# A change to a kernel

A Trainium2 kernel in raw Bass. Each change is traced through the code before it is run; then its result is given, and at the end why.

## The inputs

From the reference program:

~~~python
kernel_name = 'mk_macaron_d1_jaxref_r4_1d1b89'
~~~

The reference program's inputs, by name, type and shape:

~~~text
L0_attn_x: float32 [4, 1024, 256]
L0_attn_Wq: float32 [256, 256]
L0_attn_Wk: float32 [256, 256]
L0_attn_Wv: float32 [256, 256]
L0_attn_Wa: float32 [256, 512]
L0_attn_Wg: float32 [256, 256]
L0_attn_Wo: float32 [256, 256]
L0_attn_ln1_scale: float32 [256]
L0_attn_ln1_bias: float32 [256]
L0_attn_W1: float32 [256, 1024]
L0_attn_b1: float32 [1024]
L0_attn_W2: float32 [1024, 256]
L0_attn_b2: float32 [256]
L0_attn_ln2_scale: float32 [256]
L0_attn_ln2_bias: float32 [256]
L0_ffn_gate_w: float32 [256, 8]
L0_ffn_gate_b: float32 [8]
L0_ffn_w1: float32 [8, 256, 1024]
L0_ffn_b1: float32 [8, 1024]
L0_ffn_w2: float32 [8, 1024, 256]
L0_ffn_b2: float32 [8, 256]
~~~

## The kernel

This version passes the check below. Parts that the changes do not touch are left out, as marked.

~~~python
from contextlib import ExitStack
import concourse.bass as bass
from concourse import mybir
F32 = mybir.dt.float32
F32R = mybir.dt.float32r
BF16 = mybir.dt.bfloat16
I32 = mybir.dt.int32
ALU = mybir.AluOpType
ACT = mybir.ActivationFunctionType
AX = mybir.AxisListType.X
P = 128
BATCH, SEQ, D, F = 4, 1024, 256, 1024
N = BATCH * SEQ
NE, CAP = 8, 160
SLOTS = NE * CAP
KD, KF = D // P, F // P
NT = N // P
BT = 512
JT = BT // P
NB = N // BT
XB = 2
RB = 4
ST = SLOTS // P
BATCHES = (range(0, 2), range(2, 5), range(5, ST))
GE = 4
NG = NE // GE
GT = GE * CAP // P
GS = GE * CAP
QT = 2
QW = QT * P
RE, IM, KK, VV, GG, QQ = range(6)
NPR = 6
WE = KD * F + KF * D
# ... lines 34 to 38 left out
BIG = 8192.0
STEPS = (
# ... lines 41 to 47 stand in the diff
    (-2, "next_turn", 1), (-1, "up", 3), (1, "project", 1), (-1, "mix_norm", 1), (-1, "gelu", 3),
    (0, "tangent", 1), (-1, "split", 2), (-2, "logits", 1), (-1, "split", 3), (0, "phase", 0), (0, "gate", 0),
    (-1, "mix_turn", 1), (0, "rounding", 0), (-1, "down", 0), (1, "read", 1), (1, "project", 2),
    (0, "turns", 0), (1, "fold", 1), (-1, "out_stats", 0), (0, "turned_back", 0), (-1, "mix_split", 1),
# ... lines 52 to 58 stand in the diff
    (-2, "gelu", 7), (-1, "wo", 0), (-1, "load_quarter", 0), (-2, "split", 7), (-1, "mix_stats", 0),
    (-2, "down", 1), (-2, "out_stats", 1), (-1, "mix_norm", 0), (-1, "mix_turn", 0), (-1, "load_quarter", 1),
    (-1, "mix_split", 0), (-1, "up", 0), (-1, "gelu", 0), (-2, "out_norm", 1), (-1, "wo", 1), (-1, "up", 1),
    (-1, "gelu", 1), (-1, "split", 0), (-1, "mix_stats", 1), (-1, "up", 2), (-1, "up", 3), (-1, "split", 1),
    (-1, "gelu", 2), (-1, "split", 2), (-1, "mix_norm", 1), (-1, "gelu", 3), (-2, "next_norm", 1),
    (-1, "mix_turn", 1), (-1, "down", 0), (-1, "split", 3), (-1, "mix_split", 1), (-2, "next_turn", 1),
# ... lines 65 to 70 left out
class Chain:
    def __init__(self, eng, sem):
        self.eng, self.sem, self.base, self.n = eng, sem, 0, 0
# ... lines 74 to 77 left out
    def after(self, n=None):
        n = self.n if n is None else n
        self.eng.wait_ge(self.sem, self.base + n)
    def link(self, ins):
        self.step(ins)
        self.after()
# ... lines 84 to 87 left out
        self.par = c % 2
        self.turn = i + c // 2
# ... lines 90 to 103 left out
def norm_rows(nc, out, x, mean, rstd):
    return nc.vector.tensor_scalar(out, x, mean, rstd, ALU.subtract, ALU.mult)
def macaron_kernel(nc, x, wq, wk, wv, wa, wg, wo, ln1_s, ln1_b, w1, b1, w2, b2, ln2_s, ln2_b,
                   gate_w, gate_b, ew1, eb1, ew2, eb2, out):
    x_mid = nc.dram_tensor("x_mid", [N, D], F32, kind="Internal").ap()
    z_mid = nc.dram_tensor("z_mid", [N, D], F32, kind="Internal").ap()
    xf = x.rearrange("b s d -> (b s) d")
    outf = out.rearrange("b s d -> (b s) d")
    ctx = ExitStack()
    with ctx:
        def sb(name, shape, dt, c=ctx):
            return c.enter_context(nc.sbuf_tensor(name, shape, dt))
        cst = dict(
            ident=sb("ident", [P, P], F32), ident_r=sb("ident_r", [P, P], F32R),
            iota_p=sb("iota_p", [P, P], F32),
            before=sb("before", [P, P], F32),
# ... lines 120 to 126 left out
            gate_w=sb("gate_w_sb", [P, KD, NE], F32), gate_b=sb("gate_b_sb", [P, NE], F32),
            eb=sb("eb", [NE * KF, P], F32), eb2r=sb("eb2r", [NE * KD, P], F32),
            b1t=sb("b1t", [P, NE * KF], F32), b2t=sb("b2t", [P, NE * KD], F32),
# ... lines 130 to 135 stand in the diff
        w1_h, w1_l = sb("w1_h", [P, KD, F], F32R), sb("w1_l", [P, KD, F], F32R)
        w2_h, w2_l = sb("w2_h", [P, KF, D], F32R), sb("w2_l", [P, KF, D], F32R)
        ring0 = sb("ring0", [P, WE], F32)
        dense = dict(w_in_h=w_in_h, w_in_l=w_in_l, wo_h=wo_h, wo_l=wo_l, w1_h=w1_h, w1_l=w1_l,
# ... lines 140 to 151 stand in the diff
        sems = ctx.enter_context(Semaphores(nc))
        def sb(name, shape, dt):
            return ctx.enter_context(nc.sbuf_tensor(f"{name}_{turn}", shape, dt))
        def sem(name):
            return sems.new(f"{name}_{turn}")
        ring = [ring0] + [sb(f"ring{s}", [P, WE], F32) for s in range(1, GE)]
        xg = sb("xg", [P, ST, D], F32)
# ... lines 159 to 162 left out
        xo = sb("xo", [P, GT, D], F32)
        hot = sb("hot", [P, NT, P], BF16)
# ... lines 165 to 169 left out
        run = sb("run", [P, NE, NT], F32)
# ... lines 171 to 175 left out
        gate = sb("gate", [P, ST], F32)
        ids = [sb(f"ids{k}", [P, ST], F32) for k in range(3)]
        idx_g, idx_s = sb("idx_g", [P, ST], I32), sb("idx_s", [P, ST], I32)
        st = sb("st", [P, ST, 6], F32)
        mv = sb("mv", [P, ST, 2], F32)
        spare = sb("spare_v", [P, 1], F32)
# ... lines 182 to 193 stand in the diff
        raw_done = sem("raw_done")
        dve = sem("dve")
        gps = sem("gps")
        var_ready, rstd_ready, xn_ready = sem("var_ready"), sem("rstd_ready"), sem("xn_ready")
# ... lines 198 to 202 left out
        xg_in = [sem(f"xg_in{a}") for a in range(ST)]
# ... lines 204 to 208 left out
        otp_ready, xo_ready = sem("otp_ready"), sem("xo_ready")
        scattered = [sem(f"scattered{k}") for k in range(GT)]
# ... lines 211 to 256 left out
        def raw_view(n):
            shape = pieces[n][1].shape
            return xc[n % RB][:].rearrange("p a b -> p (a b)")[:, 0:shape[1] * shape[2]].rearrange(
                "p (k n) -> p k n", k=shape[1])
        @block.sync
        def _(sp):
            if first:
                sp.dma_start(cst["gate_w"][:], gate_w.rearrange("(k p) e -> p k e", p=P)).then_inc(gp_in, 16)
# ... lines 265 to 273 stand in the diff
                s = e % GE
                if e >= GE:
                    sp.wait_ge(down_ready, KD * (e - GE + 1))
                sp.dma_start(w1_of(s), ew1[e].rearrange("(k p) f -> p k f", p=P)).then_inc(w_in[s], 16)
# ... lines 278 to 289 stand in the diff
            if first:
                def put(t, pattern, base=0, rows=0):
                    own.step(nc.gpsimd.iota(t, pattern=pattern, base=base, channel_multiplier=rows,
                                            allow_small_or_imprecise_dtypes=True))
                own.step(nc.gpsimd.memset(cst["ident"][:], 0.0))
# ... lines 295 to 305 left out
                put(cst["tok_p"][:], [[0, 1]], rows=1)
                own.after()
                own.step(nc.gpsimd.affine_select(out=cst["ident"][:], in_=cst["ident"][:], compare_op=ALU.not_equal,
                                                 fill=1.0, base=0, pattern=[[-1, P]], channel_multiplier=1))
                own.step(nc.gpsimd.affine_select(out=cst["before"][:], in_=cst["before"][:], compare_op=ALU.is_gt,
                                                 fill=0.0, base=0, pattern=[[1, P]], channel_multiplier=-1))
# ... lines 312 to 324 stand in the diff
                        out=xg[:, a, :], out_offset=None, in_=src,
                        in_offset=bass.IndirectOffsetOnAxis(ap=idx_g[:, a:a + 1], axis=0)).then_inc(xg_in[a], 16)
            def gathered_rstd(n):
                c = slice(BATCHES[n][0], BATCHES[n][-1] + 1)
                pool.wait_ge(gvar_ready, n + 1)
                own.link(nc.gpsimd.tensor_tensor(rs[:, c], mv[:, c, 1], cst["eps_in"][:, c], ALU.add))
                nc.gpsimd.tensor_tensor(rs[:, c], rs[:, c], cst["minus_half"][:, c], ALU.pow).then_inc(grstd_ready, 1)
# ... lines 332 to 347 stand in the diff
            V = nc.vector
            if first:
                v.wait_ge(made, 1)
                own.link(V.tensor_copy(cst["ident_r"][:], cst["ident"][:]))
                v.wait_ge(bt_ready, 1)
                own.step(V.tensor_copy(cst["b1t"][:], bank[4][:, 0:NE * KF]))
                V.tensor_copy(cst["b2t"][:], bank[4][:, NE * KF:NE * (KF + KD)]).then_inc(bt_done, 1)
                def row_stats(n):
                    js = range(n % 2 * JT, (n % 2 + 1) * JT)
                    v.wait_ge(x_in[n % RB], 16 * (n // RB) + 16)
                    if n >= 2:
                        v.wait_ge(xn_ready, n - 1)
# ... lines 360 to 362 left out
                    for j in js:
                        ins = V.bn_aggr(mv[:, j, :], st[:, j, :])
                        if j < js[-1]:
                            own.step(ins)
                    ins.then_inc(var_ready, 1)
# ... lines 368 to 373 stand in the diff
                    ins.then_inc(xn_ready, 1)
                def row_logits(n):
                    v.wait_ge(lg_ready, n + 1)
                    lg = bank[2 + n % 2][:, 0:JT * NE].rearrange("p (j e) -> p j e", e=NE)
                    gb = cst["gate_b"][:].unsqueeze(1).to_broadcast([P, JT, NE])
                    V.tensor_tensor(cst["logits"][:, n * JT:(n + 1) * JT, :], lg, gb, ALU.add).then_inc(lg_done, 1)
# ... lines 380 to 386 left out
                v.wait_ge(lg_done, NB)
# ... lines 388 to 433 left out
            V.tensor_tensor(hot[:], cst["iota_p"][:].unsqueeze(1).to_broadcast([P, NT, P]),
                            row_f[:].unsqueeze(2).to_broadcast([P, NT, P]), ALU.is_equal).then_inc(hot_ready, 1)
# ... lines 436 to 446 left out
            for n, tiles in enumerate(BATCHES):
# ... lines 448 to 458 left out
                for a in tiles:
                    if a >= XB:
                        v.wait_ge(gtp_ready, a - XB + 1)
                    norm_rows(nc, xn[:, a % XB, :], xg[:, a, :], mv[:, a, 0:1],
                              rs[:, a:a + 1]).then_inc(gxn_ready, 1)
            for n, (_, hi, lo) in enumerate(pieces):
                v.wait_ge(raw_in[n % RB], 16 * (n // RB + 1))
                V.tensor_copy(hi, raw_view(n)).then_inc(raw_hi, 1)
# ... lines 467 to 482 stand in the diff
            act.wait_ge(shifted, 1)
            S.activation(r8[2], r8[0], ACT.Exp).then_inc(exped, 1)
            def turn_in(a):
                act.wait_ge(gtp_ready, a + 1)
                S.activation(xdt[:, :, a * P:(a + 1) * P],
                             bank[6 + a % 2][:, 0:KD * P].rearrange("p (k n) -> p k n", k=KD),
                             ACT.Copy).then_inc(xdt_ready, 1)
            def up(e):
# ... lines 491 to 507 left out
        def _(pe):
            T = nc.tensor
            ident = cst["ident"]
            if first:
                pe.wait_ge(made, 1)
                pe.wait_ge(gp_in, 64)
                T.transpose(bank[4][:, 0:NE * KF], cst["eb"][:], ident[0:NE * KF, 0:NE * KF])
                T.transpose(bank[4][:, NE * KF:NE * (KF + KD)], cst["eb2r"][:],
                            ident[0:NE * KD, 0:NE * KD]).then_inc(bt_ready, 1)
                pe.wait_ge(bt_done, 1)
                def row_turn(n):
                    pe.wait_ge(xn_ready, n + 1)
# ... lines 520 to 543 left out
            T.matmul(bank[3][:, NT * NE:2 * NT * NE], cst["ones"][:], m2, start=True, stop=True).then_inc(count_ready, 1)
# ... lines 545 to 557 left out
            def up(e):
# ... lines 559 to 571 left out
            def down(e):
# ... lines 573 to 576 left out
                for d in range(KD):
                    for m in range(KF):
                        ins = T.matmul(bank[4 + d][:, 0:CAP], w2_of(e % GE)[:, m, d * P:(d + 1) * P],
                                       hid[:, e % 2, m, :], start=m == 0, stop=m == KF - 1)
                    ins.then_inc(down_ready, 1)
# ... lines 582 to 588 stand in the diff
                for d in range(KD):
                    ins = T.transpose(bank[6 + a % 2][:, d * P:(d + 1) * P], eot[:, d, c], ident[:])
                ins.then_inc(otp_ready, 1)
            do = dict(turn_in=turn_in, up=up, down=down, turn_out=turn_out)
            for name, n in expert_steps():
                do[name](n)
def attention(nc, x_mid, z_mid, outf, bank, cst, dense, ring0, ew1, ew2, b1, b2, ln1_s, ln1_b, ln2_s, ln2_b):
    with ExitStack() as ctx:
        sems = ctx.enter_context(Semaphores(nc))
        def sb(name, shape, dt=F32):
            return ctx.enter_context(nc.sbuf_tensor(name, shape, dt))
        def sem(name):
            return sems.new(name)
# ... lines 602 to 608 stand in the diff
        qg = [sb(f"qg{k}", [P, KD, BT]) for k in range(2)]
# ... lines 610 to 616 stand in the diff
        yt_h = [sb(f"yt_h{k}", [P, KD, QW], F32R) for k in range(2)]
# ... lines 618 to 620 left out
        xo = sb("xq", [P, QT, D])
# ... lines 622 to 634 stand in the diff
        proj = bank[0:2]
        upb = bank[2:4]
# ... lines 637 to 648 stand in the diff
        squares, m2_ready, rho, signed = sem("squares"), sem("m2_ready"), sem("rho"), sem("signed")
        den_done, t_done = sem("den_done"), sem("t_done")
        turns, phi, rounded, frac, trig = sem("turns"), sem("phi"), sem("rounded"), sem("frac"), sem("trig")
        half_ready, ygf, ygh, yg_done = sem("half_ready"), sem("ygf"), sem("ygh"), sem("yg_done")
        wo_ready, o_attn_read = sem("wo_ready"), sem("o_attn_read")
        var = [sem(f"var{k}") for k in range(3)]
        rstd = [sem(f"rstd{k}") for k in range(3)]
        n_ready, nt_ready, yf_ready, yt_ready = sem("n_ready"), sem("nt_ready"), sem("yf_ready"), sem("yt_ready")
# ... lines 657 to 663 stand in the diff
                eng.wait_ge(s, value)
        def is_first(b):
            return isinstance(b.i, int) and b.c == 0
# ... lines 667 to 670 left out
        def run(eng, do, own, per):
            def go(b, n):
                for name, at, j in steps(b, n):
                    if name in do:
                        do[name](at, j)
            for n in range(-2, NB):
                go(Block(0, n), n)
            for k, name, j in LAST_STEPS:
                if name in do:
                    do[name](Block(0, NB + k), j)
        block = ctx.enter_context(nc.Block())
# ... lines 682 to 692 stand in the diff
                    sp.dma_start(ln1b_t[:], ln1_b.rearrange("(k p) -> p k", p=P),
                                 allow_slow_non_contiguous=True).then_inc(par_in, 16)
# ... lines 695 to 710 stand in the diff
                         ew1[0].rearrange("(k p) f -> p k f", p=P)).then_inc(ring_in, 16)
            sp.dma_start(ring0[:, KD * F:WE].rearrange("p (m d) -> p m d", m=KF),
                         ew2[0].rearrange("(m p) d -> p m d", p=P)).then_inc(ring_in, 16)
            sp.wait_ge(ring_in, 32)
        @block.gpsimd
        def _(pool):
            G = nc.gpsimd
            own = Chain(pool, gps)
            own.step(G.memset(tiny[:], TINY))
            own.step(G.memset(quarter[:], HALF_PI))
            own.step(G.memset(minus_one[:], -1.0))
            own.step(G.memset(spare[:], 0.5))
# ... lines 723 to 729 stand in the diff
                    own.step(G.tensor_tensor(shift[:], mv[:, :, 0], minus_one[:, 0:n], ALU.mult))
                own.after()
                ins = G.tensor_tensor(rs[:], rs[:], cst["minus_half"][:, 0:n], ALU.pow)
                if shift is not None:
                    own.link(ins)
                    ins = G.tensor_tensor(shift[:], shift[:], rs[:], ALU.mult)
                ins.then_inc(done, 1)
            def square(b, j):
# ... lines 738 to 759 stand in the diff
            def out_norm(b, q):
                rows = outf[bass.ds(b.n * BT + q * QW, QW), :].rearrange("(j p) d -> p j d", p=P)
                pool.wait_ge(x_ready, 2 * b.n + (q + 1))
# ... lines 763 to 773 stand in the diff
            own = Chain(v, dve)
            v.wait_ge(par_ready, 1)
            def stats(src, st, mv, n, done):
                for t in range(n):
                    own.step(V.bn_stats(st[:, t, :], src(t)))
                own.after()
                V.memset(spare_v[:], 0.0)
                for t in range(n):
                    ins = V.bn_aggr(mv[:, t, :], st[:, t, :])
# ... lines 783 to 795 stand in the diff
                                             ALU.subtract))
                for k in range(KD):
                    v.wait_ge(zh_ready, b.n * KD + (k + 1))
                    V.tensor_tensor(zt_l[:, k, :], proj[k][:], zt_h[:, k, :].bitcast(F32),
                                    ALU.subtract).then_inc(proj_read[k], 1)
            def fold(b, j):
# ... lines 802 to 805 left out
                if i == 1:
                    v.wait_ge(proj_read[0], use + (at + 2))
                    v.wait_ge(proj_ready[1], use + (at + 2))
                    V.tensor_tensor(k, k, proj[1][:], ALU.mult).then_inc(proj_read[1], 1)
                if i == 2:
                    v.wait_ge(g_tanh, b.n * 2 + (h + 1))
                    V.scalar_tensor_tensor(g, g, 1.0, proj[0][:], ALU.add, ALU.mult).then_inc(proj_read[0], 1)
                    v.wait_ge(proj_read[0], use + (at + 3))
                    v.wait_ge(proj_ready[1], use + (at + 3))
                    V.tensor_tensor(g, g, proj[1][:], ALU.mult).then_inc(proj_read[1], 1)
            def sign(b, j):
# ... lines 817 to 819 left out
            def denominator(b, j):
                own.after()
                for h in range(KD):
                    v.wait_ge(rho, b.n * 2 + (h + 1))
                    V.tensor_tensor(tg[:, h, :], tg[:, h, :], ta[:, h, :], ALU.mult).then_inc(signed, 1)
                for h in range(KD):
                    v.wait_ge(signed, b.n * 2 + (h + 1))
                    V.scalar_tensor_tensor(tc[:, h, :], tg[:, h, :], 2.0, re[:, h, :], ALU.mult,
                                           ALU.add).then_inc(den_done, 1)
            def tangent(b, h):
                v.wait_ge(den_done, b.n * 2 + (h + 1))
                own.link(V.reciprocal(tc[:, h, :], tc[:, h, :]))
                V.tensor_tensor(ta[:, h, :], im[:, h, :], tc[:, h, :], ALU.mult).then_inc(t_done, 1)
            def phase(b, j):
                for h in range(KD):
                    first = 0.0 if b.par == 0 else carry[:, h, 0:1]
                    v.wait_ge(turns, b.n * 2 + (h + 1))
                    V.tensor_tensor_scan(td[:, h, :], ta[:, h, :], ta[:, h, :], first, ALU.add,
                                         ALU.add).then_inc(phi, 1)
            def whole(b, j):
# ... lines 840 to 844 left out
            def gate(b, j):
# ... lines 846 to 860 left out
            def scan(b, part):
                k = kv[b.par]
                out, src = (k, ta) if part == 0 else (ta, tb)
                own.after()
                for h in hs:
                    first = 0.0 if b.par == 0 else carry[:, h, 1 + part:2 + part]
# ... lines 867 to 878 left out
            def gated(b, part):
                k, g = kv[b.par], qg[b.par]
                if part == 0:
# ... lines 882 to 884 left out
                    for h in hs:
                        own.after(own.n - 1 + h)
                        V.scalar_tensor_tensor(ta[:, h, :], k[:, h, :], 0.5, g[:, h, :], ALU.mult,
                                               ALU.mult).then_inc(ygf, 1)
# ... lines 889 to 892 left out
                                        ALU.subtract).then_inc(yg_done, 1)
# ... lines 894 to 902 stand in the diff
                stats(lambda t: vn[:, t, :], stq[0], mvq[0], QT, var[0])
            def mix_split(b, q):
                quarter_no = b.n * 2 + q
                v.wait_ge(yf_ready, quarter_no + 1)
                wait(v, down_ready, quarter_no)
# ... lines 908 to 914 left out
            def out_stats(b, q):
                quarter_no = b.n * 2 + q
                o = o_ffn[:].rearrange("p (t d) -> p t d", t=QT)
                v.wait_ge(down_ready, quarter_no + 1)
                stats(lambda t: o[:, t, :], stq[1], mvq[1], QT, var[1])
                v.wait_ge(var[1], quarter_no + 1)
                wait(v, o_stored, quarter_no * 16)
                wait(v, x3_ready, quarter_no)
                for t in range(QT):
                    ins = V.scalar_tensor_tensor(xo[:, t, :], o[:, t, :], mvq[1][:, t, 0:1], ln2s_b[:],
                                                 ALU.subtract, ALU.mult)
                    if t < QT - 1:
                        own.step(ins)
                ins.then_inc(o_ffn_read, 1)
            def out_norm(b, q):
# ... lines 930 to 936 stand in the diff
                    if t < QT - 1:
                        own.step(ins)
                ins.then_inc(x_ready, 1)
                v.wait_ge(x_ready, quarter_no + 1)
                wait(v, rstd[2], quarter_no)
                stats(lambda t: xo[:, t, :], stq[2], mvq[2], QT, var[2])
            def logits(b, q):
                v.wait_ge(lgq_ready, b.n * 2 + (q + 1))
                V.tensor_tensor(cst["logits"][:, bass.ds(b.n * JT + q * QT, QT), :],
                                turn_x[:, 0:QT * NE].rearrange("p (t e) -> p t e", e=NE),
# ... lines 947 to 953 stand in the diff
                own, 2 * (per_block + 2 * per_quarter) + 3)
        @block.scalar
        def _(act):
            S = nc.scalar
            own = Chain(act, actc)
            act.wait_ge(par_ready, 1)
            def norm_rows_act(out, x, rs, shift, n, done):
                for t in range(n):
                    ins = S.activation(out[:, t, :], x[:, t, :], ACT.Identity, scale=rs[:, t:t + 1],
                                       bias=shift[:, t:t + 1])
# ... lines 964 to 972 stand in the diff
            def next_norm(b, q):
                act.wait_ge(rstd[2], b.n * 2 + (q + 1))
                wait(act, x3t_ready, b.n * 2 + q)
                norm_rows_act(x3, xo, rsq[2], shq[1], QT, x3_ready)
            def z_turn(b, j):
                for k in range(KD):
                    act.wait_ge(proj_ready[k], b.n * 7 + 1)
                    S.activation(zt_h[:, k, :], proj[k][:], ACT.Copy).then_inc(zh_ready, 1)
            def read(b, j):
# ... lines 982 to 986 left out
                if i == 0:
                    if later:
                        wait(act, den_done, b.n * 2 + (h - 1))
                    S.activation(re[:, h, :], proj[0][:], ACT.Copy).then_inc(proj_read[0], 1)
                    act.wait_ge(proj_ready[1], at)
                    if later:
                        wait(act, t_done, b.n * 2 + (h - 1))
                    S.activation(im[:, h, :], proj[1][:], ACT.Copy).then_inc(proj_read[1], 1)
                if i == 1:
                    if b.c > 1 or not isinstance(b.i, int):
                        wait(act, yg_done, b.n * 2 + (h - 3))
                    S.activation(k, proj[0][:], ACT.Copy).then_inc(proj_read[0], 1)
                if i == 2:
                    S.activation(g, proj[0][:], ACT.Tanh, scale=0.5).then_inc(g_tanh, 1)
            def square(b, j):
                act.wait_ge(proj_read[0], b.n * 7 + 5)
                act.wait_ge(proj_read[1], b.n * 7 + 5)
                for h in range(KD):
                    if b.c > 0 or not isinstance(b.i, int):
                        wait(act, yg_done, b.n * 2 + (h - 1))
                    own.step(S.activation(ta[:, h, :], re[:, h, :], ACT.Square))
                    S.activation(tb[:, h, :], im[:, h, :], ACT.Square).then_inc(squares, 1)
            def root(b, j):
# ... lines 1010 to 1013 left out
            def phase(b, j):
# ... lines 1015 to 1018 left out
                for h in range(KD):
                    own.after(own.n - 1 + h)
                    S.activation(ta[:, h, :], ta[:, h, :], ACT.Copy, scale=0.15915494309189535).then_inc(turns, 1)
            def rounding(b, j):
# ... lines 1023 to 1025 left out
            def whole(b, j):
# ... lines 1027 to 1040 left out
            def gated(b, part):
                if part == 1:
                    return
                for h in range(KD):
                    act.wait_ge(ygf, b.n * 2 + (h + 1))
                    wait(act, wo_ready, b.n * 2)
                    S.activation(yg_h[:, h, :], ta[:, h, :], ACT.Copy).then_inc(ygh, 1)
# ... lines 1048 to 1054 stand in the diff
                for out in (yf, yt_h[q]):
                    for k in range(KD):
# ... lines 1057 to 1061 left out
            def gelu(b, j):
                q, m = divmod(j, KF // 2)
                act.wait_ge(up_ready[m % 2], b.n * 4 + (2 * q + m // 2 + 1))
                wait(act, h_split, b.n * 8 + (4 * q + (m - 1 if m > 1 else 0)))
# ... lines 1066 to 1071 left out
            def next_turn(b, q):
                quarter_no = b.n * 2 + q
# ... lines 1074 to 1080 stand in the diff
        def _(pe):
            T = nc.tensor
            pe.wait_ge(par_ready, 1)
            def split_matmul(out, left, right, start, stop):
                T.matmul(out, left[0], right[0], start=start, stop=False)
# ... lines 1086 to 1096 stand in the diff
                if i == 0:
                    pe.wait_ge(proj_read[1], b.n * 7 + (1 + 3 * h))
                for n in range(2):
                    wait(pe, proj_read[n], b.n * 7 + (1 + 3 * h + i))
                    c = slice((2 * i + n) * D + h * P, (2 * i + n) * D + (h + 1) * P)
# ... lines 1102 to 1105 left out
            def wo(b, q):
                quarter_no = b.n * 2 + q
                pe.wait_ge(yg_done, b.n * 2 + 2)
                wait(pe, o_attn_read, quarter_no)
# ... lines 1110 to 1115 left out
            def mix_turn(b, q):
                quarter_no = b.n * 2 + q
                pe.wait_ge(n_ready, quarter_no + 1)
                wait(pe, yf_ready, quarter_no)
# ... lines 1120 to 1124 left out
            def up(b, j):
# ... lines 1126 to 1128 left out
                wait(pe, gelu_done[m % 2], b.n * 4 + (2 * q + m // 2))
# ... lines 1130 to 1135 left out
            def down(b, q):
                quarter_no = b.n * 2 + q
                wait(pe, o_ffn_read, quarter_no)
# ... lines 1139 to 1145 left out
[:, m, c], ht_l[:, m, c]), (w2_h[:, m, :], w2_l[:, m, :]), m == 0, False)
# ... lines 1147 to 1152 left out
            def next_turn(b, q):
                quarter_no = b.n * 2 + q
                pe.wait_ge(x3_ready, quarter_no + 1)
                wait(pe, lgq_done, quarter_no)
# ... lines 1157 to 1188 left out
~~~

## The check

Each version is built for the chip and then run in the instruction-level simulator with its race detector on. The run must end, and the outputs must be finite and agree with the reference within bounds. A version can fail by a data race, a semaphore race, a deadlock, NaN or inf, wrong values, a read of memory that it has not written, or a refusal by the build. The simulator fills memory that was never written with NaN and refuses most reads of bytes that still belong to an earlier tile.

## Change 1, to the kernel above

~~~diff
--- before.py
+++ after.py
@@ -41,7 +41,7 @@
     (2, "load_z", 0), (-1, "wo", 0), (0, "read", 4), (-2, "down", 1), (-2, "gelu", 7), (-1, "load_quarter", 0),
     (-1, "load_quarter", 1), (-2, "split", 7), (0, "square", 0), (-1, "mix_stats", 0), (0, "root", 0),
     (0, "fold", 4), (-1, "mix_norm", 0), (0, "denominator", 0), (-2, "out_stats", 1), (-1, "mix_turn", 0),
-    (0, "project", 5), (-1, "mix_split", 0), (-1, "up", 0), (0, "read", 5), (1, "z_norm", 0), (0, "fold", 5),
+    (0, "project", 5), (-1, "mix_split", 0), (-1, "up", 0), (0, "read", 5), (0, "fold", 5),
     (1, "z_turn", 0), (-2, "out_norm", 1), (-1, "gelu", 0), (-1, "up", 1), (1, "z_low", 0), (0, "tangent", 0),
     (-1, "wo", 1), (1, "project", 0), (0, "gate_half", 0), (-1, "split", 0), (-1, "up", 2), (-1, "gelu", 1),
     (-2, "next_norm", 1), (-1, "mix_stats", 1), (-1, "split", 1), (1, "read", 0), (-1, "gelu", 2),
@@ -52,7 +52,7 @@
     (-1, "up", 4), (-1, "up", 5), (0, "scan", 0), (1, "project", 3), (-1, "out_norm", 0), (1, "read", 2),
     (1, "fold", 2), (0, "scan", 1), (-1, "gelu", 4), (-1, "gelu", 5), (-1, "split", 4), (-1, "up", 6),
     (-1, "next_norm", 0), (0, "rotate", 0), (-1, "next_turn", 0), (-1, "split", 5), (1, "read", 3),
-    (-1, "up", 7), (1, "project", 4), (-1, "gelu", 6), (0, "gated", 0), (2, "z_stats", 0), (0, "gated", 1),
+    (-1, "up", 7), (1, "project", 4), (-1, "gelu", 6), (0, "gated", 0), (0, "gated", 1),
     (-1, "logits", 0), (-1, "split", 6),
 )
 LAST_STEPS = (
@@ -130,6 +130,7 @@
             eps_in=sb("eps_in", [P, ST], F32), eps_ln=sb("eps_ln", [P, ST], F32),
             minus_half=sb("minus_half", [P, ST], F32),
             logits=sb("logits", [P, NT, NE], F32),
+            ln2b=sb("ln2b", [P, D], F32),
         )
         w_in_h, w_in_l = sb("w_in_h", [P, KD, NPR * D], F32R), sb("w_in_l", [P, KD, NPR * D], F32R)
         wo_h, wo_l = sb("wo_h", [P, KD, D], F32R), sb("wo_l", [P, KD, D], F32R)
@@ -140,12 +141,12 @@
                      w2_h=w2_h, w2_l=w2_l)
         dense_src = (wa, wk, wv, wg, wq, wo, w1, w2)
         bank = [ctx.enter_context(nc.psum_tensor(f"bank{k}", [P, 512], F32)) for k in range(8)]
-        expert_half_step(nc, 0, xf, x_mid, xf, bank, cst, ring0, gate_w, gate_b, ew1, eb1, ew2, eb2, dense,
+        expert_half_step(nc, 0, xf, x_mid, z_mid, ln2_b, bank, cst, ring0, gate_w, gate_b, ew1, eb1, ew2, eb2, dense,
                          dense_src)
         attention(nc, x_mid, z_mid, outf, bank, cst, dense, ring0, ew1, ew2, b1, b2, ln1_s, ln1_b, ln2_s, ln2_b)
-        expert_half_step(nc, 1, outf, outf, None, bank, cst, ring0, gate_w, gate_b, ew1, eb1, ew2, eb2, None,
+        expert_half_step(nc, 1, outf, outf, None, None, bank, cst, ring0, gate_w, gate_b, ew1, eb1, ew2, eb2, None,
                          None)
-def expert_half_step(nc, turn, src, dst, copy_from, bank, cst, ring0, gate_w, gate_b, ew1, eb1, ew2, eb2,
+def expert_half_step(nc, turn, src, dst, z_rows, shift_row, bank, cst, ring0, gate_w, gate_b, ew1, eb1, ew2, eb2,
                      dense, dense_src):
     first = turn == 0
     with ExitStack() as ctx:
@@ -182,12 +183,19 @@
         rs = sb("rs", [P, ST], F32)
         if first:
             xc = [sb(f"xc{k}", [P, JT, D], F32) for k in range(RB)]
+            xs = [xg[:, k * JT:(k + 1) * JT, :] for k in range(2)]
+            xso = hot[:].rearrange("p t n -> p (t n)").bitcast(F32)[:, 0:GT * D].rearrange("p (t d) -> p t d", d=D)
+            sto, mvo = sb("sto", [P, ST, 6], F32), sb("mvo", [P, ST, 2], F32)
+            rso = sb("rso", [P, ST], F32)
             xt = [hid[:, k].rearrange("p m n -> p (m n)")[:, 0:KD * BT].rearrange("p (k n) -> p k n", k=KD)
                   for k in range(2)]
         made = sem("made")
         gp_in = sem("gp_in")
         x_in = [sem(f"x_in{k}") for k in range(RB)]
-        copied = sem("copied")
+        z_kept, xs_kept = [sem(f"z_kept{k}") for k in range(RB)], [sem(f"xs_kept{k}") for k in range(2)]
+        xo_made = sem("xo_made")
+        xs_ready, ovar, orstd, xso_ready = sem("xs_ready"), sem("ovar"), sem("orstd"), sem("xso_ready")
+        z_scattered = [sem(f"z_scattered{k}") for k in range(GT)]
         w_in = [sem(f"w_in{k}") for k in range(GE)]
         raw_in = [sem(f"raw_in{k}") for k in range(RB)]
         raw_hi = sem("raw_hi")
@@ -265,9 +273,11 @@
                 sp.dma_start(cst["gate_b"][:], gate_b.partition_broadcast(P)).then_inc(gp_in, 16)
                 sp.dma_start(cst["eb"][:], eb1.rearrange("e (m p) -> (e m) p", p=P)).then_inc(gp_in, 16)
                 sp.dma_start(cst["eb2r"][:], eb2.rearrange("e (m p) -> (e m) p", p=P)).then_inc(gp_in, 16)
+                sp.dma_start(cst["ln2b"][:], shift_row.partition_broadcast(P)).then_inc(gp_in, 16)
                 for n in range(NB):
                     if n >= RB:
                         sp.wait_ge(tp_ready, KD * (n - RB + 1))
+                        sp.wait_ge(z_kept[n % RB], 16 * (n // RB))
                     sp.dma_start(xc[n % RB][:], src[n * BT:(n + 1) * BT, :].rearrange("(j p) d -> p j d", p=P)).then_inc(
                         x_in[n % RB], 16)
             for e in range(0 if first else 1, NE):
@@ -278,12 +288,12 @@
                 sp.dma_start(w2_of(s), ew2[e].rearrange("(m p) d -> p m d", p=P)).then_inc(w_in[s], 16)
                 if first and e == GE - 1:
                     sp.wait_ge(tp_ready, NB * KD)
+                    for k in range(RB):
+                        sp.wait_ge(z_kept[k], 16 * (NB // RB))
                     for n, (piece, _, _) in enumerate(pieces):
                         if n >= RB:
                             sp.wait_ge(raw_done, n + 1 - RB)
                         sp.dma_start(raw_view(n), piece).then_inc(raw_in[n % RB], 16)
-                        if n == RB - 1:
-                            sp.dma_start(dst, copy_from).then_inc(copied, 16)
         @block.gpsimd
         def _(pool):
             own = Chain(pool, gps)
@@ -312,13 +322,23 @@
                 own.step(nc.gpsimd.memset(cst["not_first"][:, :, 0:1], 0.0))
                 own.after()
                 nc.gpsimd.memset(rs[:], 0.0).then_inc(made, 1)
+                pool.wait_ge(gp_in, 80)
                 for n in range(NB):
                     js = slice(n % 2 * JT, (n % 2 + 1) * JT)
+                    pool.wait_ge(x_in[n % RB], 16 * (n // RB) + 16)
+                    if n >= 2:
+                        pool.wait_ge(xs_kept[n % 2], 16 * (n // 2))
+                    nc.gpsimd.tensor_tensor(xs[n % 2], xc[n % RB][:],
+                                            cst["ln2b"][:].unsqueeze(1).to_broadcast([P, JT, D]),
+                                            ALU.add).then_inc(xs_ready, 1)
                     pool.wait_ge(var_ready, n + 1)
                     own.link(nc.gpsimd.tensor_tensor(rs[:, js], mv[:, js, 1], cst["eps_in"][:, js], ALU.add))
                     nc.gpsimd.tensor_tensor(rs[:, js], rs[:, js], cst["minus_half"][:, js],
                                             ALU.pow).then_inc(rstd_ready, 1)
             pool.wait_ge(idx_ready, 1)
+            if first:
+                for k in range(2):
+                    pool.wait_ge(xs_kept[k], 16 * (NB // 2))
             def gather(tiles):
                 for a in tiles:
                     nc.gpsimd.indirect_dma_start(
@@ -332,16 +352,31 @@
             for n, tiles in enumerate((range(0, 5), range(5, 8), range(8, ST))):
                 gather(tiles)
                 gathered_rstd(n)
+            def scatter(a, to, rows, done):
+                nc.gpsimd.indirect_dma_start(
+                    out=to, out_offset=bass.IndirectOffsetOnAxis(ap=idx_s[:, a:a + 1], axis=0),
+                    in_=rows[:, a % GT, :], in_offset=None, bounds_check=N - 1,
+                    oob_is_err=False).then_inc(done[a % GT], 16)
             if first:
-                pool.wait_ge(copied, 16)
+                for k in range(RB):
+                    pool.wait_ge(z_kept[k], 16 * (NB // RB))
             for a in range(ST):
-                pool.wait_ge(xo_ready, a + 1)
-                nc.gpsimd.indirect_dma_start(
-                    out=dst, out_offset=bass.IndirectOffsetOnAxis(ap=idx_s[:, a:a + 1], axis=0),
-                    in_=xo[:, a % GT, :], in_offset=None, bounds_check=N - 1,
-                    oob_is_err=False).then_inc(scattered[a % GT], 16)
+                if first:
+                    pool.wait_ge(ovar, a + 1)
+                    own.link(nc.gpsimd.tensor_tensor(rso[:, a:a + 1], mvo[:, a, 1:2], cst["eps_in"][:, 0:1], ALU.add))
+                    nc.gpsimd.tensor_tensor(rso[:, a:a + 1], rso[:, a:a + 1], cst["minus_half"][:, 0:1],
+                                            ALU.pow).then_inc(orstd, 1)
+                    pool.wait_ge(xso_ready, a + 1)
+                    scatter(a, dst, xso, scattered)
+                    pool.wait_ge(xo_ready, a + 1)
+                    scatter(a, z_rows, xo, z_scattered)
+                else:
+                    pool.wait_ge(xo_ready, a + 1)
+                    scatter(a, dst, xo, scattered)
             for k in range(GT):
                 pool.wait_ge(scattered[k], 16 * NG)
+                if first:
+                    pool.wait_ge(z_scattered[k], 16 * NG)
         @block.vector
         def _(v):
             own = Chain(v, dve)
@@ -368,6 +403,7 @@
                 def row_norm(n):
                     v.wait_ge(rstd_ready, n + 1)
                     v.wait_ge(var_ready, n + 1)
+                    v.wait_ge(xs_ready, n + 1)
                     for t in range(JT):
                         j = n % 2 * JT + t
                         ins = norm_rows(nc, xc[n % RB][:, t, :], xc[n % RB][:, t, :], mv[:, j, 0:1], rs[:, j:j + 1])
@@ -467,16 +503,36 @@
                 v.wait_ge(raw_hi, n + 1)
                 V.tensor_tensor(lo, raw_view(n), hi.bitcast(F32), ALU.subtract).then_inc(raw_done, 1)
             for a in range(ST):
+                k = a % GT
                 v.wait_ge(otp_ready, a + 1)
                 if a >= GT:
-                    v.wait_ge(scattered[a % GT], 16)
-                V.scalar_tensor_tensor(xo[:, a % GT, :], bank[6 + a % 2][:, 0:D], gate[:, a:a + 1], xg[:, a, :],
-                                       ALU.mult, ALU.add).then_inc(xo_ready, 1)
+                    v.wait_ge((z_scattered if first else scattered)[k], 16)
+                if not first:
+                    V.scalar_tensor_tensor(xo[:, k, :], bank[6 + a % 2][:, 0:D], gate[:, a:a + 1], xg[:, a, :],
+                                           ALU.mult, ALU.add).then_inc(xo_ready, 1)
+                    continue
+                V.scalar_tensor_tensor(xo[:, k, :], bank[6 + a % 2][:, 0:D], gate[:, a:a + 1], xg[:, a, :],
+                                       ALU.mult, ALU.add).then_inc(xo_made, 1)
+                v.wait_ge(xo_made, a + 1)
+                own.link(V.bn_stats(sto[:, a, :], xo[:, k, :]))
+                V.bn_aggr(mvo[:, a, :], sto[:, a, :]).then_inc(ovar, 1)
+                if a >= GT:
+                    v.wait_ge(scattered[k], 16)
+                V.tensor_tensor(xso[:, k, :], xo[:, k, :], cst["ln2b"][:], ALU.add).then_inc(xso_ready, 1)
+                v.wait_ge(ovar, a + 1)
+                v.wait_ge(orstd, a + 1)
+                norm_rows(nc, xo[:, k, :], xo[:, k, :], mvo[:, a, 0:1], rso[:, a:a + 1]).then_inc(xo_ready, 1)
         @block.scalar
         def _(act):
             S = nc.scalar
             if first:
                 for n in range(NB):
+                    rows = slice(n * BT, (n + 1) * BT)
+                    act.wait_ge(xs_ready, n + 1)
+                    act.dma_start(dst[rows, :].rearrange("(j p) d -> p j d", p=P), xs[n % 2]).then_inc(xs_kept[n % 2], 16)
+                    act.wait_ge(xn_ready, n + 1)
+                    act.dma_start(z_rows[rows, :].rearrange("(j p) d -> p j d", p=P),
+                                  xc[n % RB][:]).then_inc(z_kept[n % RB], 16)
                     for d in range(KD):
                         act.wait_ge(tp_ready, KD * n + d + 1)
                         S.activation(xt[n % 2][:, d, :], bank[4 * (n % 2) + d][:], ACT.Copy).then_inc(xt_ready, 1)
@@ -582,7 +638,7 @@
             def turn_out(a):
                 pe.wait_ge(eo_done, KD * (-(-(a + 1) * P // CAP)))
                 if a > 1:
-                    pe.wait_ge(xo_ready, a - 1)
+                    pe.wait_ge(xo_made if first else xo_ready, a - 1)
                 else:
                     pe.wait_ge(xdt_ready, ST)
                 c = slice(a % GT * P, (a % GT + 1) * P)
@@ -602,7 +658,7 @@
         w_in_h, w_in_l, wo_h, wo_l = (dense[k] for k in ("w_in_h", "w_in_l", "wo_h", "wo_l"))
         w1_h, w1_l, w2_h, w2_l = (dense[k] for k in ("w1_h", "w1_l", "w2_h", "w2_l"))
         ident, ident_r = cst["ident"], cst["ident_r"]
-        zb = [sb(f"zb{k}", [P, JT, D]) for k in range(2)]
+        zb = [sb(f"zb{k}", [P, JT, D]) for k in range(3)]
         zt_h, zt_l = sb("zt_h", [P, KD, BT], F32R), sb("zt_l", [P, KD, BT], F32R)
         re, im = sb("re", [P, KD, BT]), sb("im", [P, KD, BT])
         kv = [sb(f"kv{k}", [P, KD, BT]) for k in range(2)]
@@ -610,7 +666,6 @@
         ta, tb, tg, tc, td = (sb(f"t_{k}", [P, KD, BT]) for k in "abgcd")
         carry = sb("carry", [P, KD, 3])
         yg_h, yg_l = sb("yg_h", [P, KD, BT], F32R), sb("yg_l", [P, KD, BT], F32R)
-        zr = [sb(f"zr{k}", [P, QT, D]) for k in range(2)]
         xr = [sb(f"xr{k}", [P, QT, D]) for k in range(2)]
         vn = sb("vn", [P, QT, D])
         yf = sb("yf", [P, KD, QW])
@@ -622,13 +677,12 @@
         x3 = sb("x3", [P, QT, D])
         x3t = sb("x3t", [P, KD, QW])
         ln1s_t, ln1b_t, b1_t = sb("ln1s_t", [P, KD]), sb("ln1b_t", [P, KD]), sb("b1_tt", [P, KF])
-        ln2s_b, ln2b_b = sb("ln2s_b", [P, D]), sb("ln2b_b", [P, D])
+        ln2s_b = sb("ln2s_b", [P, D])
         b2_raw, b2_hl = sb("b2_raw", [64, D]), sb("b2_hl", [64, D], F32R)
         b2_up, ones_r = sb("b2_up", [64, D], F32R), sb("ones_r", [64, P], F32R)
         tiny, quarter, minus_one = sb("tiny", [P, 1]), sb("quarter", [P, 1]), sb("minus_one", [P, JT])
         spare, spare_v = sb("spare", [P, 1]), sb("spare_w", [P, 1])
-        stz, stq = sb("stz", [P, JT, 6]), [sb(f"stq{k}", [P, QT, 6]) for k in range(3)]
-        mvz, rsz, shz = sb("mvz", [P, JT, 2]), sb("rsz", [P, JT]), sb("shz", [P, JT])
+        stq = [sb(f"stq{k}", [P, QT, 6]) for k in range(3)]
         shq = [sb(f"shq{k}", [P, QT]) for k in range(2)]
         mvq = [sb(f"mvq{k}", [P, QT, 2]) for k in range(3)]
         rsq = [sb(f"rsq{k}", [P, QT]) for k in range(3)]
@@ -637,12 +691,10 @@
         turn_n, turn_x, o_attn, o_ffn = bank[4:8]
         par_in, par_ready, ring_in = sem("par_in"), sem("par_ready"), sem("ring_in")
         dve, actc, gps = sem("dve_own"), sem("act_own"), sem("gps_own")
-        z_in = [sem(f"z_in{k}") for k in range(2)]
-        z_stored = [sem(f"z_stored{k}") for k in range(2)]
-        zr_in = [sem(f"zr_in{k}") for k in range(2)]
+        z_in = [sem(f"z_in{k}") for k in range(3)]
         xr_in = [sem(f"xr_in{k}") for k in range(2)]
         o_stored = sem("o_stored")
-        zvar, zrstd, z_ready, zh_ready = sem("zvar"), sem("zrstd"), sem("z_ready"), sem("zh_ready")
+        zh_ready = sem("zh_ready")
         proj_ready = [sem(f"proj_ready{k}") for k in range(2)]
         proj_read = [sem(f"proj_read{k}") for k in range(2)]
         g_tanh = sem("g_tanh")
@@ -657,7 +709,7 @@
         up_ready = [sem(f"upq_ready{k}") for k in range(2)]
         gelu_done = [sem(f"geluq_done{k}") for k in range(2)]
         h_split, down_ready, o_ffn_read = sem("h_split"), sem("downq_ready"), sem("o_ffn_read")
-        xb_ready, x_ready, x3_ready = sem("xb_ready"), sem("x_ready"), sem("x3_ready")
+        x_ready, x3_ready = sem("x_ready"), sem("x3_ready")
         x3t_ready, x3t_done, lgq_ready, lgq_done = sem("x3t_ready"), sem("x3t_done"), sem("lgq_ready"), sem("lgq_done")
         def wait(eng, s, value):
             if not isinstance(value, int) or value > 0:
@@ -682,11 +734,10 @@
         @block.sync
         def _(sp):
             def load_z(b, j):
-                rows = x_mid[bass.ds(b.n * BT, BT), :].rearrange("(j p) d -> p j d", p=P)
-                if b.c > 1 or not isinstance(b.i, int):
-                    sp.wait_ge(zh_ready, (b.n - 1) * KD)
-                    sp.wait_ge(z_stored[b.par], b.turn * 16)
-                sp.dma_start(zb[b.par][:], rows).then_inc(z_in[b.par], 16)
+                rows = z_mid[b.n * BT:(b.n + 1) * BT, :].rearrange("(j p) d -> p j d", p=P)
+                if b.n >= 3:
+                    sp.wait_ge(o_attn_read, 2 * (b.n - 2))
+                sp.dma_start(zb[b.n % 3][:], rows).then_inc(z_in[b.n % 3], 16)
                 if is_first(b):
                     sp.dma_start(ln1s_t[:], ln1_s.rearrange("(k p) -> p k", p=P),
                                  allow_slow_non_contiguous=True).then_inc(par_in, 16)
@@ -695,16 +746,12 @@
                     sp.dma_start(b1_t[:], b1.rearrange("(k p) -> p k", p=P),
                                  allow_slow_non_contiguous=True).then_inc(par_in, 16)
                     sp.dma_start(ln2s_b[:], ln2_s.partition_broadcast(P)).then_inc(par_in, 16)
-                    sp.dma_start(ln2b_b[:], ln2_b.partition_broadcast(P)).then_inc(par_in, 16)
                     sp.dma_start(b2_raw[0:1, :], b2.partition_broadcast(1)).then_inc(par_in, 16)
                     sp.dma_start(b2_raw[32:33, :], b2.partition_broadcast(1)).then_inc(par_in, 16)
             def load_quarter(b, q):
                 r = bass.ds(b.n * BT + q * QW, QW)
-                zrows = z_mid[r, :].rearrange("(j p) d -> p j d", p=P)
                 xrows = x_mid[r, :].rearrange("(j p) d -> p j d", p=P)
-                wait(sp, z_stored[b.par], b.turn * 16 + 16)
                 wait(sp, x_ready, 2 * b.n - 1 + q)
-                sp.dma_start(zr[q][:], zrows).then_inc(zr_in[q], 16)
                 sp.dma_start(xr[q][:], xrows).then_inc(xr_in[q], 16)
             run(sp, dict(load_z=load_z, load_quarter=load_quarter), Chain(sp, gps), 0)
             sp.dma_start(ring0[:, 0:KD * F].rearrange("p (k f) -> p k f", k=KD),
@@ -723,7 +770,7 @@
             own.step(G.memset(b2_hl[:].bitcast(F32), 0.0))
             own.step(G.memset(ones_r[:].bitcast(F32), 1.0))
             own.after()
-            G.memset(rsz[:], 0.0).then_inc(par_ready, 1)
+            G.memset(rsq[0][:], 0.0).then_inc(par_ready, 1)
             def power(rs, mv, eps, n, done, shift=None):
                 own.step(G.tensor_tensor(rs[:], mv[:, :, 1], cst[eps][:, 0:n], ALU.add))
                 if shift is not None:
@@ -738,22 +785,9 @@
                 for h in range(KD):
                     pool.wait_ge(squares, b.n * 2 + (h + 1))
                     G.tensor_tensor(ta[:, h, :], ta[:, h, :], tb[:, h, :], ALU.add).then_inc(m2_ready, 1)
-            def z_stats(b, j):
-                pool.wait_ge(zvar, b.n + 1)
-                power(rsz, mvz, "eps_in", JT, zrstd, shz)
-            def z_norm(b, j):
-                rows = z_mid[bass.ds(b.n * BT, BT), :].rearrange("(j p) d -> p j d", p=P)
-                pool.wait_ge(z_ready, b.n + 1)
-                pool.dma_start(rows, zb[b.par][:]).then_inc(z_stored[b.par], 16)
             def mix_stats(b, q):
                 pool.wait_ge(var[0], 2 * b.n + (q + 1))
                 power(rsq[0], mvq[0], "eps_ln", QT, rstd[0], shq[0])
-            def mix_norm(b, q):
-                if is_first(b):
-                    pool.wait_ge(par_in, 16 * 7)
-                pool.wait_ge(xr_in[q], b.n * 16 + 16)
-                G.tensor_tensor(xr[q][:], xr[q][:], ln2b_b[:].unsqueeze(1).to_broadcast([P, QT, D]),
-                                ALU.add).then_inc(xb_ready, 1)
             def out_stats(b, q):
                 pool.wait_ge(var[1], 2 * b.n + (q + 1))
                 power(rsq[1], mvq[1], "eps_ln", QT, rstd[1])
@@ -763,11 +797,9 @@
                 pool.dma_start(rows, xo[:]).then_inc(o_stored, 16)
                 pool.wait_ge(var[2], 2 * b.n + (q + 1))
                 power(rsq[2], mvq[2], "eps_in", QT, rstd[2], shq[1])
-            run(pool, dict(square=square, z_stats=z_stats, z_norm=z_norm, mix_stats=mix_stats, mix_norm=mix_norm,
+            run(pool, dict(square=square, mix_stats=mix_stats,
                            out_stats=out_stats, out_norm=out_norm), own, 2 * (3 + 2 * (3 + 1 + 3)))
             pool.wait_ge(o_stored, 16 * 2 * NB)
-            for k in range(2):
-                pool.wait_ge(z_stored[k], 16 * NB // 2)
         @block.vector
         def _(v):
             V = nc.vector
@@ -783,13 +815,9 @@
                     if t < n - 1:
                         own.step(ins)
                 ins.then_inc(done, 1)
-            def z_stats(b, j):
-                v.wait_ge(z_in[b.par], b.turn * 16 + 16)
-                wait(v, zrstd, b.n)
-                stats(lambda t: zb[b.par][:, t, :], stz, mvz, JT, zvar)
             def z_low(b, j):
                 if is_first(b):
-                    v.wait_ge(par_in, 16 * 7)
+                    v.wait_ge(par_in, 16 * 6)
                     own.step(V.tensor_copy(b2_hl[0:1, :], b2_raw[0:1, :]))
                     own.link(V.tensor_copy(b2_up[32:33, :], b2_raw[32:33, :]))
                     own.link(V.tensor_tensor(b2_hl[32:33, :], b2_raw[32:33, :], b2_up[32:33, :].bitcast(F32),
@@ -894,9 +922,9 @@
             def mix_stats(b, q):
                 quarter_no = b.n * 2 + q
                 v.wait_ge(wo_ready, quarter_no + 1)
-                v.wait_ge(zr_in[q], b.n * 16 + 16)
+                v.wait_ge(z_in[b.n % 3], b.n // 3 * 16 + 16)
                 wait(v, nt_ready, quarter_no)
-                V.tensor_tensor(vn[:], o_attn[:].rearrange("p (t d) -> p t d", t=QT), zr[q][:],
+                V.tensor_tensor(vn[:], o_attn[:].rearrange("p (t d) -> p t d", t=QT), zb[b.n % 3][:, q * QT:(q + 1) * QT, :],
                                 ALU.add).then_inc(o_attn_read, 1)
                 v.wait_ge(o_attn_read, quarter_no + 1)
                 wait(v, rstd[0], quarter_no)
@@ -930,7 +958,7 @@
                 quarter_no = b.n * 2 + q
                 v.wait_ge(o_ffn_read, quarter_no + 1)
                 v.wait_ge(rstd[1], quarter_no + 1)
-                v.wait_ge(xb_ready, quarter_no + 1)
+                v.wait_ge(xr_in[q], b.n * 16 + 16)
                 for t in range(QT):
                     ins = V.scalar_tensor_tensor(xo[:, t, :], xo[:, t, :], rsq[1][:, t:t + 1], xr[q][:, t, :],
                                                  ALU.mult, ALU.add)
@@ -947,7 +975,7 @@
                                 cst["gate_b"][:].unsqueeze(1).to_broadcast([P, QT, NE]), ALU.add).then_inc(lgq_done, 1)
             per_block = (2 * JT - 1) + 10 * KD
             per_quarter = (2 * QT - 1) + (3 * QT - 2) + (3 * QT - 2)
-            run(v, dict(z_stats=z_stats, z_low=z_low, fold=fold, square=sign,
+            run(v, dict(z_low=z_low, fold=fold, square=sign,
                         denominator=denominator, tangent=tangent, phase=phase, turns=whole, gate=gate,
                         turned_back=turned_back, scan=scan, rotate=rotate, gated=gated, mix_stats=mix_stats, mix_split=mix_split,
                         split=split, out_stats=out_stats, out_norm=out_norm, logits=logits),
@@ -964,9 +992,6 @@
                     if t < n - 1:
                         own.step(ins)
                 ins.then_inc(done, 1)
-            def z_norm(b, j):
-                act.wait_ge(zrstd, b.n + 1)
-                norm_rows_act(zb[b.par], zb[b.par], rsz, shz, JT, z_ready)
             def mix_norm(b, q):
                 act.wait_ge(rstd[0], b.n * 2 + (q + 1))
                 norm_rows_act(vn, vn, rsq[0], shq[0], QT, n_ready)
@@ -1048,7 +1073,7 @@
             def mix_turn(b, q):
                 quarter_no = b.n * 2 + q
                 if is_first(b):
-                    act.wait_ge(par_in, 16 * 7)
+                    act.wait_ge(par_in, 16 * 6)
                 act.wait_ge(nt_ready, quarter_no + 1)
                 wait(act, yt_ready, quarter_no)
                 wait(act, down_ready, quarter_no - 1)
@@ -1074,7 +1099,7 @@
                 act.wait_ge(x3t_ready, quarter_no + 1)
                 wait(act, lgq_ready, quarter_no)
                 S.activation(x3t[:].rearrange("p k n -> p (k n)"), turn_x[:], ACT.Copy).then_inc(x3t_done, 1)
-            run(act, dict(z_norm=z_norm, mix_norm=mix_norm, next_norm=next_norm, z_turn=z_turn, read=read, square=square, root=root, phase=phase, rounding=rounding, turns=whole,
+            run(act, dict(mix_norm=mix_norm, next_norm=next_norm, z_turn=z_turn, read=read, square=square, root=root, phase=phase, rounding=rounding, turns=whole,
                           gate_half=gate_half, gated=gated, mix_turn=mix_turn, gelu=gelu, next_turn=next_turn), own,
                 2 * (13 + (JT - 1) + 2 * (3 + KF + 2 * (QT - 1))))
         @block.tensor
@@ -1086,11 +1111,11 @@
                 T.matmul(out, left[0], right[1], start=False, stop=False)
                 return T.matmul(out, left[1], right[0], start=False, stop=stop)
             def z_turn(b, j):
-                pe.wait_ge(z_ready, b.n + 1)
+                pe.wait_ge(z_in[b.n % 3], b.n // 3 * 16 + 16)
                 for k in range(KD):
                     wait(pe, proj_read[k], b.n * 7)
                     for t in range(JT):
-                        ins = T.transpose(proj[k][:, t * P:(t + 1) * P], zb[b.par][:, t, k * P:(k + 1) * P], ident[:])
+                        ins = T.transpose(proj[k][:, t * P:(t + 1) * P], zb[b.n % 3][:, t, k * P:(k + 1) * P], ident[:])
                     ins.then_inc(proj_ready[k], 1)
             def project(b, j):
                 h, i = divmod(j, 3)
~~~

### Trace

1. Hunks, in diff order.
 - STEPS loses `(1,"z_norm",0)` and `(2,"z_stats",0)`.
 - `cst` gains `ln2b` [P,256].
 - Half step 0 takes `z_mid` and `ln2_b`. Half step 1 takes None, None.
 - New views: `xs` over `xg`, `xso` over `hot`. New buffers: `sto`, `mvo`, `rso`. New semaphores: `z_kept`, `xs_kept`, `xo_made`, `xs_ready`, `ovar`, `orstd`, `xso_ready`, `z_scattered`. `copied` goes.
 - SP: a fifth DMA on `gp_in`, waits on `z_kept`, and the DRAM copy removed.
 - Pool: wait `gp_in` 80, the `xs` add, `xs_kept` waits, two scatters per tile.
 - Vector: `xs_ready` wait, output norm chain.
 - ACT: two stores per row block. PE: `xo_made`.
 - Attention: `zb` becomes three, and `zr`, `ln2b_b` and the z statistics go. `par_in` target 112 becomes 96. The residual reads `xr` directly.

2. Views. `hot` holds 32*128 bf16 = 8192 B, or 2048 fp32 per partition. `xso` needs GT*D = 5*256 = 1280 fp32, so it fits. `xs[0]` and `xs[1]` cover `xg` tiles 0..3 and 4..7 of ST = 10. All are SBUF, legal for Pool, Vector and DMA.

3. Is `xs` reused too early? Pool at n=0,1 writes with no `xs_kept` wait. At n=2 it waits `xs_kept[0]` >= 16, and at n=7 `xs_kept[1]` >= 48, which is the stores of n=1,3,5. ACT issues store n after `xs_ready` n+1, so store n+2 of a parity starts only after Pool has seen store n complete. Before the gathers Pool waits for 16*(8//2) = 64 on both, and each parity has four stores. `xg` is safe.

4. `xc` trips. n=0: Pool adds from `xc[0]` after `x_in[0]` >= 16. Vector normalises in place only after `v.wait_ge(xs_ready, n + 1)`. ACT stores after `xn_ready` >= 1. SP reloads slot 0 at n=4 after `tp_ready` >= 8 and `z_kept[0]` >= 16. At the end, the raw weight loads wait for `z_kept[k]` >= 32, with two stores per slot. Pool's read of `xc` is ordered before the reload through `xs_ready`, `xn_ready` and `tp_ready`. Slot order holds.

5. Could that loop block? Pool at n=4 needs store n=2, which ACT issues after its copies of n=1. Those need PE's transposes of block 1, hence `xn_ready` 2, which Vector gives from earlier Pool results. The Vector loop order is left out, but the printed `row_stats` already needs only `xn_ready` n-1. No printed cycle appears.

6. `gp_in`. SP now issues five DMAs that each end in `.then_inc(gp_in, 16)`: `gate_w`, `gate_b`, `eb`, `eb2r`, `ln2b`. The total rises from 64 to 80. Pool waits for 80. PE still has `pe.wait_ge(gp_in, 64)`, then transposes `cst["eb"]` and `cst["eb2r"]`. With four DMAs, 64 was the full total and could be met in one way only. Does something hold the fifth DMA back, or PE until 80? SP issues `ln2b` straight after `eb2r` without a wait. PE's other wait is `made` >= 1, which Pool raises before its own `pool.wait_ge(gp_in, 80)`. Neither orders the fifth DMA against PE.

7. Following it: the Trainium skill's DMA page says each participating engine adds its own increment as its data lands, that completion is not FIFO per issuing queue, and that two in-flight DMAs sharing a semaphore can fill each other's count. It adds that HWDGE writes 16-k at once for a DMA on k engines. So 64 can be reached with part or all of `ln2b`'s 16 while part of `eb2r` (16 partitions) or `eb` (64 partitions) is missing. PE may then transpose stale bytes. The 64 is met by different sets of increments, a semaphore race, and the reads of `eb` and `eb2r` become unordered as a consequence. The edge is missing whatever timing occurs.

8. Output path, a=0: Vector writes `xo[0]` and raises `xo_made`, then bn_stats linked, bn_aggr raises `ovar`. Pool computes `rso`, with the add linked before the pow, and raises `orstd`. Vector makes `xso`, then normalises `xo`. Pool scatters both. The in-place norm follows the `xso` read on the Vector queue, with no wait between them that covers that read. At a=5 Vector waits `z_scattered[0]` >= 16 before `xo` and `scattered[0]` >= 16 before `xso`. At a=9 slot 4 is the same. Pool's waits follow Vector's production order, so there is no cycle. PE at a=2 waits `xo_made` >= 1, which releases bank 6. `hot`'s PE reads precede the expert work in PE order.

9. DRAM. Scatters into `x_mid` follow `xs_kept` 64, and those into `z_mid` follow `z_kept` 32. Pool drains both scatter sets at 16*NG = 32. Gathers read `xf`, which has no shift added. Values agree: `x_mid` carries +ln2_b once and `z_mid` the normalised row.

10. Attention `zb`. Block 3 goes to slot 0 after `o_attn_read` >= 2, both quarters of block 0. Block 7 goes to slot 1 after 10, which covers block 4. PE's `z_turn` of the old block precedes its `wo`, hence that count. `z_in[b.n % 3]` expects 16 for blocks 0..2, 32 for 3..5, 48 for 6 and 7. One DMA per slot is outstanding.

11. Does SP's `load_z` block ahead of `load_quarter`? In trip n it waits for the `mix_stats` of block n-1, quarter 1. Vector steps before that include `out_norm` of block n-2, whose `xr` was loaded in trip n-1. `out_norm` of n-1 comes later. No cycle.

12. `par_in` now has ln1_s, ln1_b, b1, ln2_s and two `b2_raw` loads: six, 96, and both remaining waits ask for 16*6. The removed Pool wait guarded only `ln2b_b`. `out_norm` waits `xr_in[q]` at b.n*16+16, and the reload still waits for `x_ready`. `rsq[0]` takes over the memset that raises `par_ready`.

13. Space in half step 0 grows by 1024+240+80+40 = 1384 B. The total cannot be formed from the printed lines. Attention shrinks.

14. Weighing: slot reuse, values and progress close. The main open place is PE's 64 out of a new 80 on `gp_in`, near the start of the kernel. The forecast is a semaphore race there, with the related unordered read of `eb`/`eb2r` as the alternative report. Doubt remains only if the detector treats DMAs of one queue as finishing in order.

Verdict before the run: it fails with a semaphore race (chance of passing: 22 in 100).

### Result

The version failed with a semaphore race.

~~~text
SemaphoreRace: PE (I-1085) waits for semaphore $101 gp_in_0 >= 64, which can be met by SP (I-52) (incremented it to 16), SP (I-53) (incremented it to 32), SP (I-54) (incremented it to 48), SP (I-55) (incremented it to 64) and also by SP (I-53) (incremented it to 32), SP (I-54) (incremented it to 48), SP (I-55) (incremented it to 64), SP (I-56) (incremented it to 80): on hardware the wait may pass after either.
~~~

## Trying a fix

Steps 6 and 7 found this fault. PE (I-1085) is `pe.wait_ge(gp_in, 64)`, and SP (I-52) to SP (I-56) are the five loads that now end on `gp_in`, the last being `ln2b`. PE's wait must ask for the full total, 80, as Pool's already does.

~~~diff
--- before.py
+++ after.py
@@ -567,5 +567,5 @@
             if first:
                 pe.wait_ge(made, 1)
-                pe.wait_ge(gp_in, 64)
+                pe.wait_ge(gp_in, 80)
                 T.transpose(bank[4][:, 0:NE * KF], cst["eb"][:], ident[0:NE * KF, 0:NE * KF])
                 T.transpose(bank[4][:, NE * KF:NE * (KF + KD)], cst["eb2r"][:],
~~~

Five increments of 16 make 80, so PE's wait can be met in one way only, and `eb` and `eb2r` have landed before the transposes. SP issues all five without waiting on PE, so no deadlock arises. What remains is a fault that this early report hid: another wait on `gp_in` in left-out lines, the same-queue read of `xo` before its in-place norm, or the scatters and stores. Chance of passing: 72 in 100.

The patched version passed the check.

The run confirms that a wait for the full total, 80, ends the race, and shows no further fault; the patched version was not run on a chip. The patch cures the fault and keeps the whole change. PE now also waits for `ln2b`, which its printed lines never read, so that overlap goes. "PE's wait must ask for the full total, 80" is too strong: a separate semaphore for `ln2b` would leave 64 exact.

## Why change 1 failed

The deciding rule is on the DMA page of the Trainium skill: completion is not FIFO per issuing engine, and DMAs in flight on one semaphore can fill each other's count. Before the change, 64 was the whole total, so the wait needed every load. A chip would be exposed too: by that page, PE could transpose bytes of `eb` or `eb2r` that have not landed; the wrong result itself is not run.

The trace in hindsight. Step 6 decided it, with a total of 80 against PE's 64 and no order on the fifth DMA, and step 7 gave the rule. Recounted, one number is false: step 4 has SP reload slot 0 at n=4 after `tp_ready` >= 8, but `KD * (n - RB + 1)` is 2 there; the order it argues still holds, since a count of 2 already needs PE's transposes of block 0. The result settles step 14's doubt: for this wait the checker does not treat the five DMAs on `gp_in`, all of one queue, as finishing in order. The unordered read of `eb` and `eb2r` from step 7 is the same fault's consequence; the patched version lacks it, since PE waits there for all 80. The patched version keeps the `xs`, `xso`, `zb` and `par_in` changes that steps 3, 4 and 8 to 12 closed. Step 5 rested partly on Vector's left-out loop order, and step 8's claim about `hot` on left-out PE lines.

To carry over. When a change adds a DMA to a semaphore that several waits share, recount the total against every engine's wait. A wait below the new total no longer names which loads have landed, unless something orders the added increment after the wait or after the increments that the wait counts.
